# A change to a kernel

A Trainium2 kernel in raw Bass. Each change is traced through the code before it is run; then its result is given, and at the end why.

## The inputs

From the reference program:

~~~python
kernel_name = 'mk_recurrent_d2_jaxref_r8_fd8f37'
~~~

The reference program's inputs, by name, type and shape:

~~~text
L0_attn_x: float32 [4, 512, 512]
L0_attn_wq: float32 [512, 512]
L0_attn_wk: float32 [512, 128]
L0_attn_wv: float32 [512, 128]
L0_attn_wo: float32 [512, 512]
L0_ffn_W_gate: float32 [512, 8]
L0_ffn_b_gate: float32 [8]
L0_ffn_W_e: float32 [8, 512, 512]
L0_ffn_b_e: float32 [8, 512]
L1_attn_Lambda_ri: float32 [64, 2]
L1_attn_p_ri: float32 [64, 2]
L1_attn_q_ri: float32 [64, 2]
L1_attn_Vc_ri: float32 [64, 64, 2]
L1_attn_Ct_ri: float32 [1, 64, 2]
L1_attn_Bp: float32 [64, 1]
L1_attn_D: float32 [1]
L1_attn_log_step: float32 [1]
L1_ffn_weight: float32 [512, 512]
L1_ffn_weight_scale_inv: float32 [4, 4]
L1_ffn_bias: float32 [512]
~~~

## The kernel

This version passes the check below. Parts that the changes do not touch are left out, as marked.

~~~python
from contextlib import ExitStack
import numpy as np
import concourse.bass as bass
from concourse import mybir
from concourse.alu_op_type import AluOpType as ALU
ACT = mybir.ActivationFunctionType
AX = mybir.AxisListType
F32 = mybir.dt.float32
BF16 = mybir.dt.bfloat16
U32 = mybir.dt.uint32
F32R = mybir.dt.float32r
I32 = mybir.dt.int32
P = 128
NB, S, D = 4, 512, 512
KB = D // P
TPB = S // P
NT = NB * TPB
H, HD, KV = 32, 16, 8
R = H // KV
E, TOPK = 8, 2
NS = 64
MT = NT * TOPK + E - 1
MPB = -(-MT // NB)
# ... lines 24 to 26 left out
KVG = 2 * KV * HD + E
NQK = KB + 1
HALF = R // 2
# ... lines 30 to 40 stand in the diff
    token_tile = 0
    for kind in PLAN:
        units.append((kind, tile if kind == "x" else token_tile))
        tile, token_tile = tile + (kind == "x"), token_tile + (kind == "o")
    assert tile == MT
    work, at = {}, 0
    for b in range(NB):
        for h, counts in enumerate(QUARTERS[b]):
            for gap, n in enumerate(counts):
                work[b, h, gap] = [(*divmod(q, KB),) for q in range(at, at + n)]
                at += n
    assert at == KB * len(units)
# ... lines 53 to 69 stand in the diff
    gathered, stored, loaded = {}, {}, {}
    places = {m: (b * KV + h, slot) for (b, h, slot), tiles in TURNS.items() for m in tiles}
    for m in range(MT):
        g, slot = places[m - 2] if m > 1 else (0, 1)
        q = 2 * g + 1 if slot == 0 else 2 * (g + 1)
        loaded.setdefault(divmod(q, 2), []).append(m)
        q -= 2 if m > 3 else 1
        stored.setdefault(divmod(q, 2), []).append(m)
        gathered.setdefault((q // 2, 0) if q > 1 and q % 2 else (max(q // 2 - 1, 0), 2), []).append(m)
    return gathered, stored, loaded
GATHERED, STORED, LOADED = rows_plan()
# ... lines 81 to 87 stand in the diff
NFIRST = COLS["minus"][1]
def constants():
    c = np.zeros((P, NCONST), np.float32)
    def put(name, a):
        c[:, COLS[name][0]:COLS[name][1]] = np.asarray(a, np.float32).reshape(-1, COLS[name][1] - COLS[name][0])
    p = np.arange(P)
    put("ident", np.eye(P))
# ... lines 95 to 104 left out
    put("i128", P * np.arange(NT)[None, :])
    put("tile", np.arange(MT)[None, :])
    put("i128m", P * np.arange(MT + 1)[None, :])
    put("iota", (p % KB * 32 + p // KB)[None, :])
    put("tilenum", np.arange(TOPK * NT)[None, :] % NT)
    put("part", p)
# ... lines 111 to 116 stand in the diff
    return c, dft.astype(np.float32)
def due(n):
    return not isinstance(n, int) or n > 0
# ... lines 120 to 128 left out
    def one(self):
        self.k += 1
        return 1
    def count(self):
        n = self.base + self.k
        assert n > 0
        return n if self.loop is None else (self.loop - self.start) * self.per + n
# ... lines 136 to 145 left out
def build(nc, x_d, wq_d, wk_d, wv_d, wo_d, wg_d, bg_d, we_d, be_d, lam_d, p_d, q_d, vct_d, ct_d, bp_d, dd_d,
          step_d, wft_d, sc_d, bf_d, const_d, dft_d, out_d):
    ctx = ExitStack()
    with ctx:
# ... lines 150 to 155 left out
        def sems(name, n):
            return [sem(f"{name}{i}") for i in range(n)]
# ... lines 158 to 162 left out
        qk_d = nc.dram_tensor("turned_parts", [NB, 2, NQK * P, S], F32).ap()
# ... lines 164 to 168 left out
        def const(name):
            return cst[:, COLS[name][0]:COLS[name][1]]
        ident = const("ident")
# ... lines 172 to 182 left out
        kt = sb("kt", [P, 2, 2, S], F32R)
# ... lines 184 to 186 left out
        number_b = sb("number_b", [P, TOPK * NT], BF16)
        d_c = sb("d_c", [P, 1])[:, :]
        roots = sb("roots", [P, 2, KB])
        slots = sb("slots", [P, TOPK, NT], U32)
        slots_i = sb("slots_i", [P, MT], U32)
        eid_i = sb("eid_i", [1, MT], I32)
# ... lines 193 to 199 stand in the diff
        def take(shape, dt=F32, restart=None):
            if restart is not None:
                used[0] = restart
            n = int(np.prod(shape[1:]))
            words = n if dt in (F32, U32, I32) else (n + 1) // 2
            a = arena[:, used[0]:used[0] + words]
            used[0] += words
            assert used[0] <= NAR, used[0]
            if dt != F32:
                a = a.bitcast(dt)
            names = "abcdef"[:len(shape) - 1]
            if len(shape) > 2:
                a = a.rearrange(f"p ({' '.join(names)}) -> p {' '.join(names)}",
                                **{m: k for m, k in zip(names, shape[1:])})
            return a
        bank = [ps(f"bank{i}", [P, D])[:, :] for i in range(6)]
# ... lines 216 to 218 left out
        def parts(name, shape, space, word):
            return nc.alloc_sbuf_tensor_at(name, shape, F32R, offset=starts[space] + 4 * word)
        a_load, a_rest = sem("a_load"), sem("a_rest")
        a_ones, a_cast = sem("a_ones"), sem("a_cast")
        a_wq, a_w = sems("a_wq", 2), sem("a_w")
        a_x = sems("a_x", TPB)
        a_stat = sems("a_stat", 2)
        a_rstd = sems("a_rstd", 2)
        a_xn = sems("a_xn", 2)
        a_store = sems("a_store", TPB)
        a_tr = sems("a_tr", 2)
        a_xt = sems("a_xt", 2)
        a_xl = sems("a_xl", 2)
        a_high, a_low = sem("a_high"), sem("a_low")
        a_q = sems("a_q", 2)
        a_kvg = sems("a_kvg", 2)
        a_rope = sems("a_rope", 2)
        a_add = sems("a_add", 2)
        a_v = sem("a_v")
        a_qt, a_qh, a_ql = sem("a_qt"), sem("a_qh"), sem("a_ql")
        a_ps = sems("a_ps", 2)
        dve_steps, pool_steps = sem("dve_steps"), sem("pool_steps")
# ... lines 241 to 285 left out
        first, second = picks[:, 0], picks[:, 1]
# ... lines 287 to 322 left out
        def sp_a(e):
# ... lines 324 to 329 left out
            e.dma_start(wkvg[:, :, 0:KV * HD], wk_d.rearrange("(k p) n -> p k n", p=P)).then_inc(a_w, 16)
            e.dma_start(wkvg[:, :, KV * HD:2 * KV * HD], wv_d.rearrange("(k p) n -> p k n", p=P)).then_inc(a_w, 16)
            e.dma_start(wkvg[:, :, 2 * KV * HD:], wg_d.rearrange("(k p) n -> p k n", p=P)).then_inc(a_w, 16)
# ... lines 333 to 336 left out
            for part in range(3):
                e.dma_start(be_f[32 * part:32 * part + E, :], be_d).then_inc(be_load, 16)
# ... lines 339 to 343 left out
            for b in range(NB):
                for u in range(TPB):
                    store_and_load(b, u, b < NB - 1)
                    if u >= 2 and b > 0:
# ... lines 348 to 358 stand in the diff
                shape = [P, TPB, E, E]
                above, equal, rank = above_of, equal_of, rank_of
                if piece == 0:
# ... lines 362 to 370 left out
                if piece == 1:
                    e.wait_ge(dve_steps, st.count())
                    lower = const("lower").rearrange("p (e j) -> p e j", e=E).unsqueeze(1).to_broadcast(shape)
                    v.tensor_tensor(equal, equal, lower, ALU.mult).then_inc(dve_steps, st.one())
                    e.wait_ge(dve_steps, st.count())
                    v.tensor_tensor(above, above, equal, ALU.add).then_inc(dve_steps, st.one())
                if piece == 2:
                    e.wait_ge(dve_steps, st.count())
                    v.tensor_reduce(rank, above, AX.X, ALU.add).then_inc(dve_steps, st.one())
                if piece == 3:
# ... lines 381 to 385 left out
                    v.tensor_tensor(chosen_b[:, of_all, :], f, s, ALU.add).then_inc(r_chosen, 1)
# ... lines 387 to 398 left out
            def low(b, u):
# ... lines 400 to 402 left out
                v.tensor_tensor(xl[:, u % 2].rearrange("p k t -> p (k t)"), turned_x(b, u)[:, :],
                                xh[:, u % 2].rearrange("p k t -> p (k t)").bitcast(F32), ALU.subtract).then_inc(a_xl[u % 2], 1)
            def rotate(b, u, name, last=None):
# ... lines 406 to 408 left out
                for i, table in enumerate(("cos", "sin")):
                    o4 = rt[:, u % 2, i, off:off + w].rearrange("p (h c d) -> p h c d", h=heads, c=2)
                    tab = const(table)[:, u * 8:u * 8 + 8].unsqueeze(1).unsqueeze(1)
                    if last is not None and i == 1:
                        e.wait_ge(dve_steps, st.count())
                        v.tensor_tensor(o4, x4, tab.to_broadcast([P, heads, 2, 8]), ALU.mult).then_inc(last, 1)
                    else:
                        v.tensor_tensor(o4, x4, tab.to_broadcast([P, heads, 2, 8]), ALU.mult).then_inc(dve_steps, st.one())
            def gate_of(b, u):
                return v.tensor_tensor(logit[:, b * TPB + u, :], ps_kvg[u % 2][:, 2 * KV * HD:KVG], bgb, ALU.add)
            def rope(b, u):
                if due(at := 4 * (nth(b, u) - 1)):
                    e.wait_ge(a_add[u % 2], at)
                if (b, u) == LAST:
                    rotate(b, u, "k")
# ... lines 424 to 430 stand in the diff
                for n in side_jobs(b, u)[0]:
                    maxima(e, 0, 0, n)
                rotate(b, u, "k")
                if (b, u) == (1, 3):
                    e.wait_ge(s4_b, 1)
                    v.tensor_copy(right_b[:, 0], bank[5][:, 3 * P:3 * P + 2 * NS].rearrange("p (n c) -> p n c", c=2)).then_inc(s4_be, 1)
# ... lines 437 to 439 left out
            def turned_low(b, u):
                e.wait_ge(a_qh, b * TPB + u + 1)
                high, low = (qk_parts[:, u // 2, c, :, (u % 2) * P:(u % 2 + 1) * P] for c in (0, 1))
                v.tensor_tensor(low, qk_turned, high.bitcast(F32), ALU.subtract).then_inc(a_ql, 1)
# ... lines 444 to 446 left out
            def sequence(b, more):
                for u in range(TPB):
                    if u == 3:
                        turned_low(b, 0)
                    elif due(b):
# ... lines 452 to 458 stand in the diff
                    rope(b, u)
                    for n in side_jobs(b, u)[1]:
# ... lines 461 to 487 left out
            for n in (4, 5, 6):
                maxima(e, 0, 1, n)
# ... lines 490 to 499 stand in the diff
            for dst, src in ((lam_b, lam_d), (left_b[:, 0], ct_d.rearrange("o n c -> (o n) c")), (left_b[:, 1], q_d), (right_b[:, 1], p_d)):
                e.dma_start(dst, src.partition_broadcast(P)).then_inc(s4_load, 16)
# ... lines 502 to 505 left out
        def numerators(e, st, c):
# ... lines 507 to 514 left out
            v.tensor_tensor(num[:, c], num[:, c], num_t, ALU.add if c == 0 else ALU.subtract).then_inc(dve_steps, st.one())
            e.wait_ge(dve_steps, st.count())
        def dve_s4(e, st, b, h):
# ... lines 518 to 521 left out
            piece, h = divmod(at, 6)
# ... lines 523 to 530 left out
            if h == 0:
                if piece == 0:
                    e.wait_ge(s4_step, 1)
                v.tensor_copy(col[:, 0:4], tab[:, :, bass.ds(piece, 1)]).then_inc(dve_steps, st.one())
# ... lines 535 to 539 left out
                v.tensor_scalar(den_r, lam_r, col[:, 4:5], col[:, 0:1], ALU.mult, ALU.add).then_inc(dve_steps, st.one())
                v.tensor_scalar(den_a, lam_i, col[:, 3:4], None, ALU.mult).then_inc(dve_steps, st.one())
                v.tensor_scalar(den_i, lam_r, col[:, 5:6], col[:, 1:2], ALU.mult, ALU.add).then_inc(dve_steps, st.one())
# ... lines 543 to 557 left out
            for c, x, y, op in ((0, n_r, n_i, ALU.add), (1, n_i, n_r, ALU.subtract)):
# ... lines 559 to 561 left out
                if h == 3 + 2 * c:
                    tt(big[2], big[0], big[1], op)
                    v.tensor_reduce(part_sum[:, c], big[2], AX.X, ALU.add).then_inc(dve_steps, st.one())
# ... lines 565 to 612 left out
        def dve_tap_parts(e):
            e.wait_ge(s4_parts, 1)
            nc.vector.tensor_copy(tap_parts, bank[5]).then_inc(s4_taken, 1)
        def dve_taps(e, st):
# ... lines 617 to 619 left out
            v.tensor_copy(taps[:, P:P + D], bank[5]).then_inc(dve_steps, st.one())
            e.wait_ge(dve_steps, st.count())
            v.tensor_tensor(taps[:, P:P + 1], taps[:, P:P + 1], d_c, ALU.add).then_inc(s4_row, 1)
        def pe_s4(e):
            t = nc.tensor
            e.wait_ge(s4_bw, 1)
            t.matmul(bank[5][:, 3 * P:3 * P + 2 * NS], bp_w[0:NS, :], vct[0:NS].rearrange("p n c -> p (n c)"), start=True, stop=True).then_inc(s4_b, 1)
        def pe_taps(e, c):
# ... lines 628 to 636 left out
            if c == 1:
                e.wait_ge(s4_taken, 1)
                t.matmul(bank[5], const("sel")[:, 0:1].to_broadcast([P, P]), tap_parts, start=True, stop=True).then_inc(s4_taps, 1)
# ... lines 640 to 644 left out
        BIAS = [(0, "round"), (1, "round"), (2, "round"), (1, "rest"), (2, "rest"), (1, "round"), (2, "round"), (2, "rest"), (2, "round")]
        def bias_part(e, n):
            part, step = BIAS[n]
            rows = slice(32 * part, 32 * part + E)
# ... lines 649 to 651 left out
            if step == "round":
                nc.gpsimd.tensor_copy(be3[rows, :], be_f[rows, :]).then_inc(m_be, 1)
            else:
                nc.gpsimd.tensor_tensor(be_f[rows, :], be_f[rows, :], be3[rows, :], ALU.subtract).then_inc(m_be, 1)
            e.wait_ge(m_be, n + 1)
        def pool_a(e, st):
            g = nc.gpsimd
            e.wait_ge(a_load, 16)
            def inverse_root(b, u):
                e.wait_ge(a_stat[u % 2], nth(b, u))
                g.tensor_tensor(rstd[:, u, :], mv[:, u, 1:2], const("eps"), ALU.add).then_inc(pool_steps, st.one())
                g.tensor_tensor(shift[:, u, :], mv[:, u, 0:1], const("minus"), ALU.mult).then_inc(pool_steps, st.one())
                e.wait_ge(pool_steps, st.count())
                g.tensor_tensor(rstd[:, u, :], rstd[:, u, :], const("half"), ALU.pow).then_inc(pool_steps, st.one())
                e.wait_ge(pool_steps, st.count())
                g.tensor_tensor(shift[:, u, :], shift[:, u, :], rstd[:, u, :], ALU.mult).then_inc(a_rstd[u % 2], 1)
# ... lines 668 to 676 stand in the diff
                g.memset(vb[:, :, :, HD + 1:], 0.0).then_inc(b_init, 1)
                e.wait_ge(b_init, 4)
            def add(b, u):
# ... lines 680 to 708 left out
        def act_a(e):
# ... lines 710 to 727 left out
            def value_columns(b, u):
                e.wait_ge(a_rope[u % 2], nth(b, u))
                nc.scalar.copy(v_tok[:, b, u, :], ps_kvg[u % 2][:, KV * HD:2 * KV * HD]).then_inc(a_v, 1)
# ... lines 731 to 741 left out
            def sequence(b, more):
                for u in range(TPB):
# ... lines 744 to 760 left out
                    if (b, u) == (1, 0):
                        e.wait_ge(a_rest, 32)
                        nc.scalar.copy(tri_b[:, :], const("tri")).then_inc(a_cast, 1)
                        nc.scalar.copy(number_b[:, :], const("tilenum")).then_inc(a_cast, 1)
                    if (b, u) == (1, 1):
                        e.wait_ge(s4_load, 128)
                        nc.scalar.activation(bp_w[0:NS, :], ident[0:NS, :], ACT.Identity, bias=bp_c[0:NS, :], scale=0.0).then_inc(s4_bw, 1)
                        nc.scalar.activation(inv_step, log_step, ACT.Exp, scale=-1.0).then_inc(s4_step, 1)
                    if (b, u) == (1, 2):
                        nc.scalar.copy(sel_e[:, :, :], const("sel").unsqueeze(2).to_broadcast([P, E, P])).then_inc(a_cast, 1)
# ... lines 771 to 786 left out
            for n in range(4):
                exps(e, 0, 0, n)
            turned_high(NB - 1, 2)
            for n in range(4, 8):
                exps(e, 0, 0, n)
# ... lines 792 to 798 stand in the diff
        def pe_a(e):
            t = nc.tensor
            e.wait_ge(a_ones, 1)
            keep_awake(18, bank[7])
# ... lines 803 to 873 left out
            values(e, 0, 0, ORDER[0])
            scores(e, (8,), (0, 1), (), None)
            values(e, 0, 0, ORDER[1])
            scores(e, (9,), (0, 1), (), None)
            e.wait_ge(b_e, NJ)
            keep_awake(9, bank[2])
# ... lines 880 to 886 stand in the diff
            def tt(out, a, b, op):
                v.tensor_tensor(out, a, b, op).then_inc(dve_steps, st.one())
                e.wait_ge(dve_steps, st.count())
            def total(out, a):
                v.tensor_reduce(out, a, AX.X, ALU.add).then_inc(dve_steps, st.one())
# ... lines 892 to 898 left out
            lower = compared[:, 0:E * E].rearrange("p (e j) -> p e j", e=E)
            tt(lower, tiles_of.unsqueeze(1).to_broadcast([P, E, E]), const("lower").rearrange("p (e j) -> p e j", e=E), ALU.mult)
            total(end_b, lower)
            v.tensor_tensor(end_a, end_b, tiles_of, ALU.add).then_inc(dve_steps, st.one())
            v.scalar_tensor_tensor(out=pos, in0=end_b.unsqueeze(1).to_broadcast([P, NT, E]), scalar=float(P), in1=ahead,
                                   op0=ALU.mult, op1=ALU.add).then_inc(dve_steps, st.one())
# ... lines 905 to 907 left out
            v.tensor_copy(slots[:, :, :], slot_f).then_inc(dve_steps, st.one())
            e.wait_ge(dve_steps, st.count())
            v.tensor_scalar(slot_r, slots[:, :, :], P - 1, None, ALU.bitwise_and).then_inc(dve_steps, st.one())
# ... lines 911 to 914 left out
        def dve_tiles(e, st):
# ... lines 916 to 918 left out
            v.tensor_tensor(of_tile[:, :, 0, :], slot_q.rearrange("p k n -> p (k n)").unsqueeze(2).to_broadcast(shape),
                            const("i128m")[:, 0:MT].unsqueeze(1).to_broadcast(shape), ALU.is_equal).then_inc(dve_steps, st.one())
# ... lines 921 to 924 left out
            v.tensor_scalar(of_tile[:, :, 0, :], of_tile[:, :, 0, :], const("part"), None, ALU.mult).then_inc(r_tile, 1)
        def dve_places(e):
            shape = [P, ON_DVE, P]
            nc.vector.tensor_tensor(of_place[:, 0:ON_DVE], slot_p.rearrange("p k n -> p (k n)")[:, 0:ON_DVE].unsqueeze(2).to_broadcast(shape),
                                    const("iota").unsqueeze(1).to_broadcast(shape), ALU.is_equal).then_inc(r_place, 1)
# ... lines 930 to 937 left out
        def dve_tokens(e, st):
            v = nc.vector
            e.wait_ge(r_back, 1)
            v.tensor_scalar(eid_f, of_slot[:, MT:2 * MT], float(P), None, ALU.mult).then_inc(dve_steps, st.one())
            e.wait_ge(dve_steps, st.count())
            v.tensor_tensor(eid_f, eid_f, of_slot[:, 0:MT], ALU.add).then_inc(r_tokens, 1)
# ... lines 944 to 947 left out
        def dve_experts(e, st):
# ... lines 949 to 954 left out
            v.tensor_reduce(eid_f, cmp, AX.X, ALU.add).then_inc(dve_steps, st.one())
            e.wait_ge(dve_steps, st.count())
            v.tensor_scalar(eid_f, eid_f, float(E - 1), None, ALU.min).then_inc(dve_steps, st.one())
# ... lines 958 to 980 left out
        qt = parts("qt", [P, 2, 2, HALF, S], "arena", 0)
        take([P, 2, 2, HALF, S], restart=0)
        pt = take([P, 2, len(BLOCKS), HALF, P], restart=4352)
        vb = take([P, TPB, KV, VW])
        NG = KV
        QB = S // 32
        oe = take([P, QB, VW])
        o2 = take([P, QB, 2 * HD])
        PAIRS = NG // 2
        ot = take([P, PAIRS + 1, TPB, P])
        OT_END = used[0]
        xr = [s_tok[:, NB - 1, u] for u in (1, 2, 3)]
        xg = [take([P, D])]
# ... lines 994 to 1002 stand in the diff
        left_b = take([P, 2, NS, 2])
        right_b = take([P, 2, NS, 2])
# ... lines 1005 to 1012 left out
        sums = take([P, 2, KB, 4])
        hx = take([P, 6, KB, 2])
# ... lines 1015 to 1021 stand in the diff
        b_s1, b_m, b_mx = sem("b_s1"), sem("b_m"), sem("b_mx")
        b_s2, b_e, b_sel, b_pv = sem("b_s2"), sem("b_e"), sem("b_sel"), sem("b_pv")
        b_o, b_on, b_o2 = sem("b_o"), sem("b_on"), sem("b_o2")
        b_p, b_s = sem("b_p"), sem("b_s")
        m_xt, m_y, m_ye = sem("m_xt"), sem("m_y"), sem("m_ye")
        m_x, m_xs, m_xl, m_st = sems("m_x", 3), sems("m_xs", 3), sems("m_xl", 2), sems("m_st", 2)
# ... lines 1028 to 1033 stand in the diff
        S1_BANK = (bank[0], bank[1], bank[5])
        S2_BANK = (bank[2], bank[3], bank[6])
        PROJECT_BANK = (7, 1, 6, 3)
        m_be = sem("m_be")
        def nth_of(per, b, h, k):
            return b * (NG * per) + (h * per + k)
        def next_group(b, h, n):
            return b + (h + n) // NG, (h + n) % NG
# ... lines 1042 to 1045 left out
        def load_first(e):
            e.wait_ge(b_init, 4)
            for half in range(2):
                e.wait_ge(a_ps[half], 16)
            q_rows = qk_d[0][:, 0:R * HD, :].rearrange("c (s i r) t -> c s i (r t)", s=2, r=HALF)
            k_rows = qk_d[0][:, D:D + 2 * HD, :].rearrange("c (g i) t -> c i g t", g=2)
            for s in range(2):
                for piece, (of_q, of_k) in enumerate(((0, 0), (0, 1), (1, 0))):
# ... lines 1054 to 1064 stand in the diff
                    e.wait_ge(a_xn[par], NT // 2)
            if not due(b) and h == 2:
                for u in (2, 3):
# ... lines 1068 to 1086 stand in the diff
                if due(at := nth_of(4, b, 0, 0)):
                    e.wait_ge(b_pv, at)
                e.wait_ge(a_v, (b + 1) * TPB)
                alone(e)
                g.tensor_copy(vb[:, :, :, 0:HD], v_tok[:, b].rearrange("p t (h d) -> p t h d", h=KV)).then_inc(b_v, 1)
            def select(b, h, j):
                e.wait_ge(b_e, nth_of(NJ, b, h, SELECT_AFTER[j]))
                alone(e)
                diag = pt[:, :, BLOCKS.index((j, j))]
                g.affine_select(out=diag, in_=diag, compare_op=ALU.is_ge, fill=0.0, base=0,
                                pattern=[[0, 2], [0, HALF], [1, P]], channel_multiplier=-1).then_inc(b_sel, 1)
# ... lines 1098 to 1119 left out
            def next_gather(b, h, slot):
                for m in GATHERED.get((b * NG + h, slot), ()):
                    gather(m)
            values(0)
            for b in range(NB):
                go(b)
# ... lines 1126 to 1136 stand in the diff
            scores_in = s1_bank(b, h, n)
            at, heads = 0, (0, 1) if kind == 4 else (kind % 2,) * 2
            queries = QUERIES_OF[kind]
            for r, q in zip(heads, queries):
                w = P * (q + 1)
                part = scores_in[:, at:at + w]
                i = v.tensor_tensor_reduce(out=part, in0=part, in1=const("mask")[:, S - w:], scale=1.0, scalar=LOWEST, op0=ALU.add, op1=ALU.max,
# ... lines 1144 to 1165 stand in the diff
                e.wait_ge(b_pv, nth_of(4, b, h, 4))
                if due(at := nth_of(1, b, h, 0)):
                    e.wait_ge(b_on, at)
                v.transpose(oe.rearrange("p q c -> p (q c)"), bank[4]).then_inc(b_o, 1)
            def normalise(b, h):
                e.wait_ge(b_o, nth_of(1, b, h, 1))
                v.reciprocal(rsum, oe[:, :, HD]).then_inc(dve_steps, st.one())
# ... lines 1173 to 1177 left out
            def pair_rows(b, i):
                e.wait_ge(b_on, nth_of(1, b, 2 * i, 2))
# ... lines 1180 to 1195 left out
            def go(b):
                for h in range(1 if b == 0 else 0, NG):
# ... lines 1198 to 1219 stand in the diff
                    if (b, h) == (NB - 1, NG - 1):
                        dve_tap_parts(e)
# ... lines 1222 to 1235 left out
        def projected(e, b, u, from_bank=7):
            e.wait_ge(b_p, b * TPB + (u + 1))
            nc.scalar.copy(s_tok[:, b, u, :], bank[from_bank]).then_inc(b_s, 1)
        def exps(e, b, h, n):
            s, i = n % 2, n // 2
            e.wait_ge(b_s2, nth_of(NJ, b, h, n + 1))
            if due(at := nth_of(4, b, h, VALUES_OF[i] - 4)):
                e.wait_ge(b_pv, at)
            first, second = (BLOCKS.index(block) for block in PAIRED[i])
            nc.scalar.activation(pt[:, s, first:second + 1:second - first].rearrange("p c r q -> p c (r q)"),
                         s2_bank(b, h, n).rearrange("p (c x) -> p c x", c=2), ACT.Exp, scale=HD ** -0.5).then_inc(b_e, 1)
        def act_b(e):
            a = nc.scalar
            def expert_y(m):
# ... lines 1250 to 1252 left out
                a.activation(yo[:, m % 2, :], bank[7], ACT.Relu).then_inc(m_ye, 1)
            def results(b, h, *gaps):
                for kind, n in ended(b, h, *gaps):
                    if kind == "x":
                        expert_y(n)
                    else:
# ... lines 1259 to 1278 stand in the diff
                    for half in range(2):
                        e.wait_ge(a_ps[half], 16 * NB)
            for u in range(2):
                gate(e, 0, u)
        def scores(e, of_first, g1, of_second, g2):
            for n in range(max(len(of_first), len(of_second))):
                if g1 is not None and n < len(of_first):
                    scores_1(e, *g1, of_first[n])
                if g2 is not None and n < len(of_second):
# ... lines 1288 to 1302 stand in the diff
                e.wait_ge(b_m, at)
            stack = qt_first if alone_in_bank else qt[:, h // 2 % 2, h % 2]
            rows = slice(64 * s, 64 * s + ROWS)
            r, queries = None if kind == 4 else kind % 2, QUERIES_OF[kind]
            at = 0
            for x, q in enumerate(queries):
# ... lines 1309 to 1313 left out
        def scores_2(e, b, h, n):
            t = nc.tensor
            s, i = n % 2, n // 2
            if n == 0:
                e.wait_ge(b_mr, nth_of(32, b, h, 32))
            if (b, h) == (0, 1) and n == 0:
                e.wait_ge(a_ql, NT)
                e.wait_ge(b_e, NJ)
# ... lines 1322 to 1324 left out
            rows = slice(64 * s, 64 * s + ROWS + 2)
            pair = PAIRED[i]
            queries = qt[rows, h // 2 % 2, h % 2].rearrange("p r (t q) -> p t r q", q=P)
            def keys(j):
                return kt[rows, h // 2 % 2, h % 2, j * P:(j + 1) * P]
            if pair[0][0] == pair[1][0]:
                j, q = pair[0]
                i = t.matmul(to, keys(j), queries[:, q:q + 2], start=True, stop=True)
            else:
                for x, (j, q) in enumerate(pair):
                    i = t.matmul(to[:, x * HALF * P:(x + 1) * HALF * P], keys(j), queries[:, q],
                                 start=(x == 0), stop=True, skip_group_check=True)
            i.then_inc(b_s2, 1)
# ... lines 1338 to 1349 stand in the diff
                    e.wait_ge(b_v, b + 1)
            e.wait_ge(b_e, nth_of(NJ, b, h, VALUES_AFTER[j]))
            e.wait_ge(b_sel, nth_of(4, b, h, ORDER.index(j) + 1))
            at = BLOCKS.index((j, j))
            for r in range(R):
                i = nc.tensor.matmul(bank[4][VW * r:VW * (r + 1), j * P:], vb[:, j, h, :], pt[:, r // HALF, at:at + TPB - j, r % HALF, :],
                             start=(j == ORDER[0]), stop=(j == ORDER[-1]), skip_group_check=True)
            i.then_inc(b_pv, 1)
        def pe_b(e):
# ... lines 1359 to 1361 left out
            def bank_free(n):
                if n > 0:
                    kind, done = UNITS[n - 1]
                    e.wait_ge(m_ye if kind == "x" else b_s, done + 1)
            def expert(m, k):
                if k == 0:
                    if m == 0:
                        e.wait_ge(r_slot_rows, 1)
                        e.wait_ge(r_eid, 1)
                        e.wait_ge(e_load, 16 * KB * E)
# ... lines 1372 to 1380 left out
            def project(b, u, k, to=7):
                if u == 0 and k == 0:
                    e.wait_ge(b_wo, 16 * 2 * R)
# ... lines 1384 to 1387 left out
            def quarters(b, h, gap):
                for n, k in WORK[b, h, gap]:
                    kind, at = UNITS[n]
                    if k == 0:
                        bank_free(n)
                    if kind == "x":
                        expert(at, k)
                    else:
                        project(at // TPB, at % TPB, k)
            ex = {}
            def go(b):
# ... lines 1399 to 1417 stand in the diff
                    for u, k in taken[first:end]:
                        if (u, k) == (0, 0):
                            e.wait_ge(m_ye, MT)
                        if (u, k) == (1, 0):
                            e.wait_ge(b_me, NB * NG)
                        if (u, k) == (2, 0):
                            e.wait_ge(b_e, NB * NG * NJ)
                        project(b, u, k, PROJECT_BANK[u])
                e.wait_ge(b_m, NB * NG * NJ)
# ... lines 1427 to 1447 left out
        def sp_b(e):
# ... lines 1449 to 1459 left out
            def stores(b, h, *gaps):
                for kind, m in ended(b, h, *gaps):
                    if kind == "x":
                        e.wait_ge(m_ye, m + 1)
                        e.dma_start(y_t[m], yo[:, m % 2, :]).then_inc(m_st[m % 2], 16)
            def go(b):
                for h in range(NG):
# ... lines 1467 to 1477 stand in the diff
                    if (b, h) in WEIGHTS:
                        out_weights(WEIGHTS.index((b, h)))
# ... lines 1480 to 1492 left out
            def out_weights(r):
                for g in range(2):
                    at = VW * r + HD * g
                    e.dma_start(wo[at:at + HD], wo_d.rearrange("(k g r d) n -> g r d k n", g=2, r=R, d=HD)[g, r]).then_inc(b_wo, 16)
            for s in range(2):
                maximum_rows(e, 0, 0, s)
            for par in range(2):
# ... lines 1500 to 1506 stand in the diff
        c_y = w_e[:, 2:4].rearrange("p e (t k) d -> p (e t) k d", k=TOPK)
        dft = [v_tok.rearrange("p b u n -> p (b u n)").rearrange("p (k n) -> p k n", k=KB), s_tok[:, NB - 1]]
        c_xn = w_e[:, 6, 0:2]
        c_g, c_o = c_g_o[:, 0:2], c_g_o[:, 2:4]
        c_xh = parts("c_xh", [P, 2, KB, P], "arena", 0)
        c_xl = parts("c_xl", [P, 2, KB, P], "arena", 2 * D)
# ... lines 1513 to 1525 left out
        c_lo = sems("c_lo", 2)
        c_ld, c_ga = sems("c_ld", TPB), sems("c_ga", TPB)
        c_gate, c_x1, c_stat, c_root, c_r, c_n = (sems(n, 2) for n in ("c_gate", "c_x1", "c_stat", "c_root", "c_r", "c_n"))
        c_tr, c_te, c_lin, c_conv, c_pre, c_sil, c_prod, c_done = (
            sems(n, 2) for n in ("c_tr", "c_te", "c_lin", "c_conv", "c_pre", "c_sil", "c_prod", "c_done"))
        c_out = sems("c_out", TPB)
        def gate(e, b, u):
            e.wait_ge(c_ga[u], b * 32 + 32)
            nc.scalar.activation(c_y[:, u, 1, :], c_y[:, u, 0, :], ACT.Silu, scale=1.0 / TOPK).then_inc(c_gate[u % 2], 1)
        def sp_c(e):
            e.wait_ge(m_y, MT)
# ... lines 1537 to 1562 left out
        def rows(e, b, u):
            if not due(b) and not due(u):
                e.wait_ge(m_y, MT)
                for par in range(2):
                    e.wait_ge(m_st[par], 16 * ((MT + 1 - par) // 2))
# ... lines 1568 to 1852 left out
~~~

## The check

Each version is built for the chip and then run in the instruction-level simulator with its race detector on. The run must end, and the outputs must be finite and agree with the reference within bounds. A version can fail by a data race, a semaphore race, a deadlock, NaN or inf, wrong values, a read of memory that it has not written, or a refusal by the build. The simulator fills memory that was never written with NaN and refuses most reads of bytes that still belong to an earlier tile.

## Change 1, to the kernel above

~~~diff
--- before.py
+++ after.py
@@ -30,11 +30,11 @@
 BLOCKS = [(j, t) for j in range(TPB) for t in range(j, TPB)]
 PAIRED = [((0, 0), (0, 1)), ((0, 2), (0, 3)), ((2, 2), (2, 3)), ((1, 1), (3, 3)), ((1, 2), (1, 3))]
 ORDER = [0, 2, 3, 1]
-GAPS = 5
+GAPS = 4
 PLAN = "x" * 12 + ("ooxoo" + "x" * 9) * 2 + "ooxoo" + "x" * 6
-SIX, EIGHT = (2, 1, 1, 1, 1), (2, 2, 1, 1, 2)
+SIX, MIDDLE, FRONT = (2, 2, 2, 0), (2, 4, 2, 0), (4, 2, 2, 0)
 NONE = (0,) * GAPS
-SIZES = [NONE, (0, 0, 0, 2, 2)] + [SIX, EIGHT] * 12 + [SIX, SIX] + [SIX, EIGHT, (2, 2, 1, 1, 0), NONE]
+SIZES = [NONE, (0, 0, 2, 2)] + [SIX, MIDDLE, SIX, FRONT] * 6 + [SIX, SIX] + [SIX, MIDDLE, SIX, NONE]
 QUARTERS = [SIZES[KV * b:KV * (b + 1)] for b in range(NB)]
 def schedule():
     units, tile = [], 0
@@ -53,17 +53,17 @@
     return units, work
 UNITS, WORK = schedule()
 def times_of(k):
-    return {UNITS[n][1]: 4 * (b * KV + h) + min(gap, 3) for (b, h, gap), quarters in WORK.items() for n, q in quarters
+    return {UNITS[n][1]: GAPS * (b * KV + h) + gap for (b, h, gap), quarters in WORK.items() for n, q in quarters
             if q == k and UNITS[n][0] == "x"}
 def ended(b, h, *gaps):
     return [UNITS[n] for gap in gaps for n, k in WORK[b, h, gap] if k == KB - 1]
 def turns():
     first, last, at = times_of(0), times_of(KB - 1), {}
     for m in range(MT):
-        t = first[m] - 2 + m if m < 2 else max(first[m] - 2, last[m - 2])
-        t += -1 if t % 2 == 0 and (m < 2 or t > last[m - 2]) else t % 2 == 0
-        assert t < first[m]
-        at.setdefault((t // (4 * KV), t // 4 % KV, t % 4 // 2), []).append(m)
+        free = last[m - 2] if m > 1 else GAPS
+        slots = [t for t in range(free, first[m]) if t % GAPS in (1, 2)]
+        t = max([t for t in slots if t < first[m] - 1] or slots)
+        at.setdefault((t // (GAPS * KV), t // GAPS % KV, t % GAPS - 1), []).append(m)
     return at
 TURNS = turns()
 def rows_plan():
@@ -81,7 +81,7 @@
 COLS = {}
 _at = 0
 for _name, _n in (("ident", P), ("half", 1), ("eps", 1), ("minus", 1), ("mask", S), ("tri", P), ("cos", TPB * 8), ("sin", TPB * 8), ("s4", 16),
-                  ("lower", E * E), ("i128", NT), ("i128m", MT + 1), ("tile", MT), ("iota", P), ("tilenum", TOPK * NT), ("part", 1), ("sel", E)):
+                  ("lower", E * E), ("i128", NT), ("i128m", MT + 1), ("tile", MT), ("iota", P), ("tilenum", TOPK * NT), ("part", 1), ("sel", E), ("less", 1)):
     COLS[_name] = (_at, _at + _n)
     _at += _n
 NCONST = _at
@@ -111,6 +111,7 @@
     put("half", -0.5)
     put("eps", EPS)
     put("minus", -1.0)
+    put("less", -1.0 * (p // 8 % 8 == 1))
     put("sel", np.arange(E)[None, :] == p[:, None] % 32)
     ang = 2 * np.pi * ((np.arange(D)[:, None] * np.arange(D)[None, :]) % D) / D
     dft = np.stack([np.cos(ang), -np.sin(ang)]) / D
@@ -193,7 +194,7 @@
         be3 = sb("be3", [P, D], BF16)
         sel_e = sb("sel_e", [P, E, P], BF16)
         inv_step = sb("inv_step", [P, 1])[:, :]
-        NAR = 18440
+        NAR = 18640
         starts["arena"] = aligned(nc.sbuf_base)
         arena = sb("arena", [P, NAR])
         used = [0]
@@ -348,11 +349,13 @@
                         store_parts(e, b - 1, u - 2)
                     if (b, u) == (NB - 2, 0):
                         load_first(e)
-            load_stacks(e, 0, 0)
+            for h in (0, 1):
+                load_stack(e, 0, h)
         def dve_a(e, st):
             v = nc.vector
             v.memset(ones_b[:, :], 1.0).then_inc(a_ones, 1)
             v.memset(be3[:, :], 0.0).then_inc(dve_steps, st.one())
+            v.memset(m_cols, 0.0).then_inc(dve_steps, st.one())
             e.wait_ge(a_load, 16)
             def ranks(b, piece):
                 of_all = slice(b * TPB, (b + 1) * TPB)
@@ -424,7 +427,7 @@
                     gate_of(b, u).then_inc(dve_steps, st.one())
                     for piece in range(TPB):
                         ranks(b, piece)
-                    maxima_rows(e, 0, 0)
+                    maxima_rows(e, st, 0, 0)
                     rotate(b, u, "q", a_rope[u % 2])
                     return
                 rotate(b, u, "q")
@@ -452,7 +455,7 @@
                         turned_low(b - 1, u + 1)
                     ahead(b, u, more, 3, statistics)
                     if (b, u) == LAST:
-                        maxima_parts(e, st, 0, 0)
+                        maxima_columns(e, 0, 0)
                         ranks(b - 1, u)
                     ahead(b, u, more, 1, low)
                     ahead(b, u, more, 3, moments)
@@ -490,10 +493,10 @@
             turned_low(NB - 1, 3)
             for n in range(7, NJ):
                 maxima(e, 0, 1, n)
-            maxima_parts(e, st, 0, 1)
-            maxima_rows(e, 0, 1)
+            maxima_columns(e, 0, 1)
+            maxima_rows(e, st, 0, 1)
             dve_experts(e, st)
-            for n in (0, 1):
+            for n in (0, 1, 2):
                 maxima(e, 0, 2, n)
             st.close()
         def act_s4_loads(e):
@@ -668,9 +671,9 @@
             def constant_columns():
                 e.wait_ge(a_rstd[0], 2)
                 e.wait_ge(a_rstd[1], 1)
-                g.memset(kt[32:64].bitcast(F32), 1.0).then_inc(b_init, 1)
+                g.memset(kt[32:64].bitcast(F32), -1.0).then_inc(b_init, 1)
                 e.wait_ge(b_init, 1)
-                g.memset(kt[96:P].bitcast(F32), 1.0).then_inc(b_init, 1)
+                g.memset(kt[96:P].bitcast(F32), -1.0).then_inc(b_init, 1)
                 e.wait_ge(b_init, 2)
                 g.memset(vb[:, :, :, HD:HD + 1], 1.0).then_inc(b_init, 1)
                 e.wait_ge(b_init, 3)
@@ -792,7 +795,6 @@
             turned_high(NB - 1, 3)
             for n in (8, 9):
                 exps(e, 0, 0, n)
-            maximum_rows(e, 0, 1, 1)
         def keep_awake(n, to):
             for _ in range(n):
                 nc.tensor.matmul(to, ones_b[:, :], ones_b[:, :].unsqueeze(1).to_broadcast([P, KB, P]), start=True, stop=True, skip_group_check=True)
@@ -880,7 +882,7 @@
             turn_maxima(e, 0, 1)
             for j in ORDER[2:]:
                 values(e, 0, 0, j)
-            scores(e, (0, 1), (0, 2), (), None)
+            scores(e, (0, 1, 2), (0, 2), (), None)
             keep_awake(6, bank[2])
         def dve_slots(e, st):
             v = nc.vector
@@ -994,9 +996,11 @@
         xgt = take([P, 2, D])
         yo = take([P, 2, D])
         row_max = take([P, R, TPB])
-        m_parts = parts("m_parts", [P, 2, 2, HALF * TPB], "arena", used[0])
-        take([P, 2, 2, HALF * TPB])
-        m_rows = take([P, P])[0:2 * 2 * HALF * TPB]
+        m_cols = take([P, 2, 8, HALF * TPB])
+        m_high = parts("m_high", [P, P], "arena", used[0])
+        take([P, P])
+        m_rows = parts("m_rows", [P, P], "arena", used[0])
+        take([P, P])
         rsum = take([P, QB])
         be_f = take([P, D])
         xg += [be_f]
@@ -1015,7 +1019,7 @@
         w_r, w_i, sq = (take([P, KB]) for _ in range(3))
         b_init = sem("b_init")
         b_first = sem("b_first")
-        b_ld = sems("b_ld", 2)
+        b_ld = sems("b_ld", 4)
         b_wo = sem("b_wo")
         b_v = sem("b_v")
         b_tm, b_me, b_mr = sem("b_tm"), sem("b_me"), sem("b_mr")
@@ -1028,6 +1032,7 @@
         NJ = len(BLOCKS)
         ROWS = 3 * HD
         NLD = 2 * 3 * 2
+        LOADS = 2 * 2 * 2
         SELECT_AFTER = [max(n for n in range(NJ) if (j, j) in PAIRED[n // 2]) + 1 for j in range(TPB)]
         VALUES_AFTER = [max(n for n in range(NJ) for t in range(j, TPB) if (j, t) in PAIRED[n // 2]) + 1 for j in range(TPB)]
         VALUES_OF = [max(ORDER.index(j) for j, _ in pair) + 1 for pair in PAIRED]
@@ -1054,11 +1059,11 @@
                     at = 64 * s + HD * piece
                     e.dma_start(kt[at:at + HD, 0].bitcast(F32), k_rows[of_k]).then_inc(b_first, 16)
                     e.dma_start(qt_first[at:at + HD].bitcast(F32).rearrange("i r t -> i (r t)"), q_rows[of_q, s]).then_inc(b_first, 16)
-        def load_stacks(e, b, h):
+        def load_stack(e, b, h):
             e.wait_ge(b_init, 4)
             for half in range(2):
                 e.wait_ge(a_ps[half], 16 * (b + 1))
-            if due(at := nth_of(NJ, b, h, -2 * NJ)):
+            if due(at := nth_of(NJ, b, h, -3 * NJ)):
                 e.wait_ge(b_s2, at)
             if not due(b) and h == 0:
                 for par in range(2):
@@ -1068,19 +1073,20 @@
                     e.wait_ge(a_store[u], 16 * NB)
                 for par in range(2):
                     e.wait_ge(a_kvg[par], NT // 2)
-            buf = h // 2 % 2
-            q_rows = qk_d[b][:, R * HD * h:R * HD * (h + 2), :].rearrange("c (g s i r) t -> c s i g (r t)", g=2, s=2, r=HALF)
-            k_rows = qk_d[b][:, D + HD * h:D + HD * (h + 2), :].rearrange("c (g i) t -> c i g t", g=2)
+            keys, queries, loaded = kt[:, h // 2 % 2, h % 2], qt[:, h // 2 % 2, h % 2], b_ld[h % 4]
+            k_rows = qk_d[b][:, D + HD * h:D + HD * (h + 1), :]
+            q_rows = qk_d[b][:, R * HD * h:R * HD * (h + 1), :].rearrange("c (s i r) t -> s c i (r t)", s=2, r=HALF)
             for s in range(2):
-                for piece, (of_q, of_k) in enumerate(((0, 0), (0, 1), (1, 0))):
-                    at = 64 * s + HD * piece
-                    if (b, h) != (0, 0):
-                        e.dma_start(kt[at:at + HD, buf].bitcast(F32), k_rows[of_k]).then_inc(b_ld[buf], 16)
-                    e.dma_start(qt[at:at + HD, buf].bitcast(F32).rearrange("i g r t -> i g (r t)"), q_rows[of_q, s]).then_inc(b_ld[buf], 16)
+                at = 64 * s
+                if b or h > 1:
+                    e.dma_start(keys[at:at + 2 * HD].bitcast(F32), k_rows).then_inc(loaded, 16)
+                    e.dma_start(keys[at + 2 * HD:at + ROWS].bitcast(F32), k_rows[0]).then_inc(loaded, 16)
+                e.dma_start(queries[at:at + HD].bitcast(F32).rearrange("i r t -> i (r t)"), q_rows[s, 0]).then_inc(loaded, 16)
+                e.dma_start(queries[at + HD:at + ROWS].bitcast(F32).rearrange("i r t -> i (r t)"), q_rows[s]).then_inc(loaded, 16)
         def maximum_rows(e, b, h, s):
             e.wait_ge(b_me, nth_of(1, b, h, 1))
             at = 64 * s + ROWS
-            e.dma_start(qt[at:at + 2, h // 2 % 2, h % 2].bitcast(F32), m_rows[8 * TPB // 2 * s:8 * TPB // 2 * (s + 1), :]).then_inc(b_mr, 16)
+            e.dma_start(qt[at:at + 2, h // 2 % 2, h % 2].bitcast(F32), m_rows[64 * s:64 * s + 2 * HALF * TPB].bitcast(F32)).then_inc(b_mr, 16)
         def pool_b(e, st):
             g = nc.gpsimd
             def values(b):
@@ -1126,11 +1132,13 @@
             st.close()
         QUERIES_OF = ((3,), (3,), (2, 0), (2, 0), (1, 1))
         LOWEST = -3.0e38
-        def first_half(n):
-            return (n + 1) % 2, n // 2
+        def first_half(b, h, n):
+            return (n + (b * NG + h < 2)) % 2, n // 2
+        def turned_at(b, h):
+            return bank[(0, 1)[h] if b * NG + h < 2 else 4][:, 0:P]
         def maxima(e, b, h, n):
             v = nc.vector
-            s, kind = first_half(n)
+            s, kind = first_half(b, h, n)
             if n == 0 and due(at := nth_of(1, b, h, 0)):
                 e.wait_ge(b_mx, at)
             e.wait_ge(b_s1, nth_of(NJ, b, h, n + 1))
@@ -1144,22 +1152,19 @@
                                            accum_out=row_max[:, HALF * s + r, q:q + 1])
                 at += w
             i.then_inc(b_m, 1)
-        def maxima_parts(e, st, b, h):
+        def maxima_columns(e, b, h):
+            e.wait_ge(b_m, nth_of(NJ, b, h, NJ))
+            rows = row_max.rearrange("p (s r) t -> p s (r t)", s=2)
+            nc.vector.tensor_copy(m_cols[:, :, 0:2], rows.unsqueeze(2).to_broadcast([P, 2, 2, HALF * TPB])).then_inc(b_mx, 1)
+        def maxima_rows(e, st, b, h):
             v = nc.vector
-            e.wait_ge(b_m, nth_of(NJ, b, h, NJ))
-            if due(at := nth_of(1, b, h, 0)):
-                e.wait_ge(b_tm, at)
-            e.wait_ge(dve_steps, st.count())
-            rows = row_max.rearrange("p (s r) t -> p s (r t)", s=2)
-            v.tensor_scalar(m_parts[:, :, 0], rows, -1.0, None, ALU.mult).then_inc(dve_steps, st.one())
-            e.wait_ge(dve_steps, st.count())
-            v.scalar_tensor_tensor(out=m_parts[:, :, 1], in0=rows, scalar=-1.0, in1=m_parts[:, :, 0].bitcast(F32),
-                                   op0=ALU.mult, op1=ALU.subtract).then_inc(b_mx, 1)
-        def maxima_rows(e, b, h):
             e.wait_ge(b_tm, nth_of(1, b, h, 1))
             if due(at := nth_of(32, b, h, 0)):
                 e.wait_ge(b_mr, at)
-            nc.vector.tensor_copy(m_rows, S1_BANK[nth_of(NJ, b, h, NJ + 2) % 3][0:2 * 2 * HALF * TPB, 0:P]).then_inc(b_me, 1)
+            v.tensor_copy(m_high[:, :], turned_at(b, h)).then_inc(dve_steps, st.one())
+            e.wait_ge(dve_steps, st.count())
+            v.scalar_tensor_tensor(out=m_rows[:, :], in0=m_high[:, :].bitcast(F32), scalar=const("less"), in1=turned_at(b, h),
+                                   op0=ALU.mult, op1=ALU.add).then_inc(b_me, 1)
         def dve_b(e, st):
             v = nc.vector
             def rows_of(b, h):
@@ -1198,22 +1203,22 @@
                     following = next_group(b, h, 1) if b * NG + h + 1 < NB * NG else None
                     after = next_group(b, h, 2) if b * NG + h + 2 < NB * NG else None
                     if following:
-                        for n in (2, 3, 4):
+                        for n in (3, 4, 5, 6):
                             maxima(e, *following, n)
                     done, later = next_group(b, h, -1), h > 0 and following
                     rows_of(*done)
                     if not later:
                         divided(*done)
                     if following:
-                        for n in range(5, NJ):
+                        for n in (7, 8, 9):
                             maxima(e, *following, n)
-                        maxima_parts(e, st, *following)
+                        maxima_columns(e, *following)
                     for m in TURNS.get((b, h, 0), ()):
                         expert_x(m)
                     if following:
-                        maxima_rows(e, *following)
+                        maxima_rows(e, st, *following)
                     if after:
-                        for n in (0, 1):
+                        for n in (0, 1, 2):
                             maxima(e, *after, n)
                     if later:
                         divided(*done)
@@ -1259,20 +1264,15 @@
                         projected(e, n // TPB, n % TPB)
             def go(b):
                 for h in range(1 if b == 0 else 0, NG):
-                    for n in (0, 1, 2):
+                    for n in (0, 1, 2, 3):
                         exps(e, b, h, n)
                     results(b, h, 0)
-                    for n in (3, 4, 5):
+                    for n in (4, 5, 6):
                         exps(e, b, h, n)
                     results(b, h, 1)
-                    for n in (6, 7):
+                    for n in (7, 8, 9):
                         exps(e, b, h, n)
-                    results(b, h, 2)
-                    if b * NG + h + 1 < NB * NG:
-                        maximum_rows(e, *next_group(b, h, 1), 1)
-                    for n in (8, 9):
-                        exps(e, b, h, n)
-                    results(b, h, 3, 4)
+                    results(b, h, 2, 3)
             for b in range(NB):
                 go(b)
                 if b == 0:
@@ -1288,15 +1288,14 @@
                     scores_2(e, *g2, of_second[n])
         def scores_1(e, b, h, n):
             t = nc.tensor
-            s, kind = first_half(n)
+            s, kind = first_half(b, h, n)
             alone_in_bank = (b, h) == (0, 0)
             if n == 0 and alone_in_bank:
                 e.wait_ge(b_first, 16 * NLD)
             elif n == 0:
-                buf = h // 2 % 2
-                e.wait_ge(b_ld[buf], b * (2 * 16 * NLD) + 16 * NLD * (h // 4 + 1) - (16 * NLD // 2 if buf == 0 else 0))
-            if n == 2 and due(at := nth_of(1, b, h, 0)):
-                e.wait_ge(b_me, at)
+                e.wait_ge(b_ld[h % 4], 16 * LOADS * (2 * b + h // 4 + 1) - (16 * LOADS // 2 if h % 4 < 2 else 0))
+            if n == 2 and b == 0 and h in (1, 2):
+                e.wait_ge(b_me, h)
             if (b, h) == (0, 1) and n == 0:
                 e.wait_ge(b_m, NJ)
             elif due(at := nth_of(NJ, b, h, n if alone_in_bank else n - 2)):
@@ -1338,12 +1337,15 @@
         def turn_maxima(e, b, h):
             t = nc.tensor
             e.wait_ge(b_mx, nth_of(1, b, h, 1))
-            t.transpose(S1_BANK[nth_of(NJ, b, h, NJ + 2) % 3][0:2 * 2 * HALF * TPB, 0:P], m_parts.rearrange("p s c x -> p (s c x)").bitcast(F32), ident)\
-                .then_inc(b_tm, 1)
+            if due(at := nth_of(1, b, h, -1)):
+                e.wait_ge(b_o, at)
+            t.transpose(turned_at(b, h), m_cols.rearrange("p s c x -> p (s c x)"), ident).then_inc(b_tm, 1)
         def values(e, b, h, j):
             if j == 0:
                 if (b, h) == (0, 0):
                     e.wait_ge(r_slot_rows, 1)
+                if b * NG + h + 1 < NB * NG:
+                    e.wait_ge(b_me, nth_of(1, b, h, 2))
                 if due(at := nth_of(1, b, h, 0)):
                     e.wait_ge(b_o, at)
                 if h == 0:
@@ -1399,19 +1401,16 @@
                 for h in range(1 if b == 0 else 0, NG if b < NB - 1 else NG - 1):
                     following = next_group(b, h, 1)
                     after = next_group(b, h, 2) if b * NG + h + 2 < NB * NG else None
-                    scores(e, (2, 3, 4), following, (0, 1, 2), (b, h))
+                    scores(e, (3, 4, 5, 6), following, (0, 1, 2, 3), (b, h))
                     quarters(b, h, 0)
-                    scores(e, (5, 6, 7), following, (3, 4, 5), (b, h))
+                    scores(e, (7, 8, 9), following, (4, 5, 6), (b, h))
                     quarters(b, h, 1)
-                    scores(e, (8, 9), following, (6, 7), (b, h))
-                    values(e, b, h, 0)
+                    turn_maxima(e, *following)
+                    scores(e, (0, 1, 2), after, (7, 8, 9), (b, h))
                     quarters(b, h, 2)
-                    turn_maxima(e, *following)
-                    scores(e, (0, 1), after, (8, 9), (b, h))
+                    for j in ORDER:
+                        values(e, b, h, j)
                     quarters(b, h, 3)
-                    for j in ORDER[1:]:
-                        values(e, b, h, j)
-                    quarters(b, h, 4)
             def last_group(b, h):
                 taken = (0, 0), (0, 1), (0, 2), (1, 0), (1, 1), (1, 2), (2, 0), (2, 1), (2, 2), (3, 0), (3, 1), (3, 2)
                 def fill(first, end):
@@ -1467,11 +1466,12 @@
                     stores(b, h, 0, 1)
                     shuffles(b, h, 0)
                     if b * NG + h + 1 < NB * NG:
-                        maximum_rows(e, *next_group(b, h, 1), 0)
-                    if h % 2 and b * NG + h + 3 < NB * NG:
-                        load_stacks(e, *next_group(b, h, 3))
+                        for s in range(2):
+                            maximum_rows(e, *next_group(b, h, 1), s)
+                    if b * NG + h + 4 < NB * NG:
+                        load_stack(e, *next_group(b, h, 4))
                     shuffles(b, h, 1)
-                    stores(b, h, 2, 3, 4)
+                    stores(b, h, 2, 3)
                     transform(b, h)
                     if (b, h) in STORES:
                         store_parts(e, NB - 1, STORES.index((b, h)))
@@ -1500,7 +1500,8 @@
                 e.wait_ge(a_kvg[par], NT // 2)
             for x in (E - 2, E - 1):
                 load_expert(e, x)
-            load_stacks(e, 0, 2)
+            for h in (2, 3):
+                load_stack(e, 0, h)
             for b in range(NB):
                 go(b)
         w_lin, c_x, c_g_o = w_e[:, 0], w_e[:, 1], w_e[:, 7]
~~~

### Trace

1. The diff, hunk by hunk.
- `GAPS` 5→4, with new `SIX/MIDDLE/FRONT` and `SIZES`. `times_of` and `turns` are re-derived.
- New constant column `less`. `NAR` goes 18440→18640.
- `load_stacks` (a pair) becomes `load_stack` (one group), with four `b_ld` semaphores, `LOADS=8` and a `b_s2` guard at -3 groups.
- `dve_a`: a memset of `m_cols`. `maxima_parts` becomes `maxima_columns`; `maxima_rows` now also makes the high/low split.
- `kt` constant rows 1.0→-1.0.
- `act_a` and `act_b` lose `maximum_rows(...,1)`; `sp_b` issues both halves.
- `pe_a`: score 2 of group (0,2) is issued early, and DVE takes it early too.
- Arena: `m_cols`, `m_high` and `m_rows` of 128 words each.
- `first_half` depends on the group. `turned_at` is bank 0, 1, then 4.
- `scores_1`: the `b_ld` and `b_me` waits change. `turn_maxima` gains a `b_o` wait. `values` with `j == 0` gains a `b_me` wait.
- `pe_b`, `act_b` and `dve_b` are resequenced.

2. Schedule. PLAN has 12+10+10+1+6 = 39 "x", and MT = 16·2+7 = 39. With 12 "o" there are 51 units, or 204 quarters. `SIZES` sums to 4 + 28·6 + 12 + 20 = 204 and has 2+24+2+4 = 32 entries. Both counts agree with `assert at == KB * len(units)`.

3. `turns`. Tile 0 has first = 6 and free = 4, so the slots are [5]; the filtered list is empty and `or slots` gives t=5, group 1 slot 0. Tile 1 has first = 8, and t=6 gives slot 1. In the middle, any three successive pairs of quarters include a gap 1 or 2, since the longest run of gap 0 is FRONT's two pairs. `max` therefore never sees an empty list.

4. Numbers in the maxima. HALF=2 and TPB=4, so `m_cols` is 2·8·8 = 128 columns. After the transpose, maxima sit at rows 64s+8c+x with c=0,1. `less` is -1 where p//8%8==1, which is rows 8–15 and 72–79. Then c=0 gives the value rounded to F32R, and c=1 gives value minus high. With `kt` constant rows at -1.0 this subtracts the maximum. `m_rows[64*s:64*s+16]` holds 16·128 = 2048 elements, and the destination is 2·2·512 = 2048. The values are right, and the sign moved consistently from the -1.0 multiply into `kt`.

5. Operands. The `scalar_tensor_tensor` reads one PSUM tensor (`turned_at`), one SBUF tensor and a [P,1] SBUF scalar. VectorE allows one PSUM tensor input, and this has just one. The write-then-read of `m_high` is closed by `e.wait_ge(dve_steps, st.count())`.

6. Space. The arena grows by 384-160 = 224 words against 200 more in NAR. The old end depends on takes in left-out lines, so the total cannot be formed. Whether phase A's own arena buffers reach `m_cols` also lies in left-out lines.

7. Loads. Group (0,0) puts only 4 DMAs on `b_ld[0]` (queries): the keys are skipped for `b or h > 1` false. The same holds for h=1 on `b_ld[1]`. For h=4, the wait is 128·2-64 = 192 = 64+128. For h=2 it is 128. These match.

8. Bank 4 in the steady state. `turn_maxima` of following f waits `b_o >= f-1`, so every earlier group's output has been transposed out of bank 4. Then `values(b,h,0)` waits `b_me >= g+2`, which is the copy of f's turned maxima out of bank 4. In `pe_b` the order is `turn_maxima(e, *following)`, the scores, then `values`, so the turn precedes the wait. DVE reaches `maxima_rows(following)` after `maxima` 7..9, whose scores PE has already issued. For g=1: b_me ≥ 3, turn of group 2 gives b_tm=3, and rows give b_me=3. That is sound.

9. Does the same wait hold in the prologue, where `values` is called from `pe_a`? The new lines are
`if b * NG + h + 1 < NB * NG: e.wait_ge(b_me, nth_of(1, b, h, 2))`.
For (0,0): 0+0+1 < 32 is true, and `nth_of(1,0,0,2)` = 0·8+(0·1+2) = 2. So the first `values(e, 0, 0, ORDER[0])`, with ORDER[0]=0, waits for b_me ≥ 2.

10. Who raises b_me? Only `maxima_rows` does, once per group (`.then_inc(b_me, 1)`). Group (0,0) in `rope` at LAST brings it to 1. Group (0,1) in the tail of `dve_a` brings it to 2, but it first executes `e.wait_ge(b_tm, nth_of(1, b, h, 1))` with h=1, so b_tm ≥ 2. The increments of b_tm come only from `turn_maxima`. The second is `turn_maxima(e, 0, 1)` in `pe_a`.

11. Where is that call? The printed PE order is `values(ORDER[0])`, `scores (8,)`, `values(ORDER[1])`, `scores (9,)`, wait on `b_e`, `keep_awake(9, bank[2])`, then `turn_maxima(e, 0, 1)`. It stands after the blocked call on the same engine. The turn also needs b_mx ≥ 2, whose `maxima_columns` waits b_m ≥ 20, and scores 8 and 9 of group (0,1) are behind the blocked call too. PE's sequencer waits in its own stream, so nothing later on PE can feed it.

12. Could an unseen line give an earlier second turn? `maxima_columns(0,1)` needs all ten scores of (0,1), and the last two are issued only in the printed lines after the blocked call. An early turn would therefore wait for scores still to come as well. The cycle is: PE b_me≥2 → DVE `maxima_rows(0,1)` → b_tm≥2 → PE. It is independent of timing. The wait belongs to groups whose turned maxima share bank 4; here group 1 is turned in bank 1.

13. Other places. `scores_1` at n=2 for (0,1) waits b_me≥1, satisfied by group 0. For (0,2) it waits ≥2, after the turn. In `act_b` no ACT wait depends on the removed `maximum_rows`, and both halves are now on SP. `scores_2` still waits b_mr ≥ 32 per group from two DMAs of 16.

14. Weighing. The arena total stays unproved, but nothing printed shows an overflow. The self-blocking wait in `pe_a` is certain on every schedule and comes before any group output. The forecast is that PE stops at `values(0,0,0)`, with DVE stuck in the maxima of group (0,1), and the run ends as a deadlock.

Verdict before the run: it deadlocks (chance of passing: 4 in 100).

### Result

The version deadlocked.

~~~text
DeadlockException: Deadlock detected!
simulate(): machine quiescent with 14 timeline(s) still parked — deadlock:
  Core 0: PE waits for DVE, DVE waits for PE.
  The program has branches, so an instruction said to be still to come may never run.
  Core 0: PE is stuck at I-7187 (EventSemaphore, just before kernel.py:1357): b_me (Sem179) is 1 and must be >= 2. DVE I-1595 (TensorScalarPtr, kernel.py:1166) would add 1, but comes 11 instructions after I-1584, where DVE is stuck; 30 more instructions would add to it.
  Core 0: DVE is stuck at I-1584 (CustomDveAnt, kernel.py:1151): b_s1 (Sem181) is 18 
~~~

## Trying a fix

Steps 9 to 12 found this cycle: PE parks at b_me 1, needing 2, while DVE parks in maxima with b_s1 18, before its increment. The message is cut there. The wait must skip group (0,0), whose following group turns in bank 1, and stay where bank 4 is shared.

~~~diff
--- before.py
+++ after.py
@@ -1345,5 +1345,5 @@
                 if (b, h) == (0, 0):
                     e.wait_ge(r_slot_rows, 1)
-                if b * NG + h + 1 < NB * NG:
+                if 0 < b * NG + h < NB * NG - 1:
                     e.wait_ge(b_me, nth_of(1, b, h, 2))
                 if due(at := nth_of(1, b, h, 0)):
~~~

Without the wait for (0,0), PE issues scores 8 and 9 of (0,1), then its turn, so b_me can reach 2. Group 2 is the first turned in bank 4, and values of group 1 still wait for b_me 3. No count or space changes. The remaining risk is a later fault hidden by this stop, in the left-out gather, expert or arena lines; the printed later waits balance. Chance of passing: 85 in 100.

The patched version passed the check.

The pass confirms that the prologue gets past group (0,0) and that the remaining waits suffice in the simulator; the patched version was not run on a chip. The patch cures the fault and gives up nothing of the change. "The wait must skip group (0,0)" is too strong: moving both early `values` calls in `pe_a` behind `turn_maxima(e, 0, 1)`, in their order, would also break the cycle; that was not run. Both must move, because the call for `ORDER[0]` has `start=True` and must come first in bank 4.

## Why change 1 failed

An engine's stream cannot pass a wait whose increment depends on its own later instructions. The rule follows from the code, since PE runs `pe_a` in order. Before the change `values` had no `b_me` wait, and the turned maxima lay in `S1_BANK`, away from bank 4.

A chip would hang too, though this was not run. The Trainium skill's architecture page gives each engine its own instruction stream, synchronised through semaphores.

The trace in hindsight. The forecast of a deadlock was right, for the right cause; steps 9 to 12 decided it and hold. Step 12 draws the cycle through `maxima_rows`; the message shows DVE stopping earlier, in the maxima of group (0,1), as steps 11 and 14 also allow. Step 6 left the arena total open; the patched version has the same takes and `NAR` and passes, so the total fits.

To carry over. When a steady-state wait is added to a helper that the prologue also calls, compute its threshold for the first group, and check that no increment it needs depends on instructions later on the same engine, here the scores and the turn of group (0,1).
